# A change to a kernel

A Trainium2 kernel in raw Bass. Each change is traced through the code before it is run; then its result is given, and at the end why.

## The inputs

From the reference program:

~~~python
kernel_name = 'mk_cond_resid_d1_seqx_r4_586c96'
~~~

The reference program's inputs, by name, type and shape:

~~~text
x: float32 [128, 64, 1024]
cond_512: float32 [128, 128]
L0_cond_weights: float32 [4, 64, 64, 3]
L0_cond_biases: float32 [4, 64]
L0_cond_mod_w: float32 [4, 64, 128]
L0_cond_mod_b: float32 [4, 64]
~~~

## The kernel

This version passes the check below. Parts that the changes do not touch are left out, as marked.

~~~python
from contextlib import ExitStack
import concourse.bass as bass
from concourse import mybir
ALU = mybir.AluOpType
ACT = mybir.ActivationFunctionType
F32 = mybir.dt.float32
F32R = mybir.dt.float32r
B = 128
C = 64
NG = 4
NGR = B // NG
NC = NG * C
Q = 2
NQ = B // Q
L2 = 512
XW = L2 + 4
EC = 32
XR = 4
XH = 3
TR = 3
NP = 4
ND = 2
EPS = 1e-8 * (C * 9)
PROLOGUE = [(0, 0), (0, 1), (0, 2), (0, 3), (1, 0), (1, 1), (0, 4), (0, 5), (0, 6)]
FIRST = [[(1, 2), (1, 3)], [(1, 4), (1, 5), (1, 6)], [(2, 0), (2, 1)], [(2, 2), (2, 3)]]
SLOTS = [[(1, 4), (1, 5), (1, 6)], [(2, 0), (2, 1)], [(2, 2)], [(2, 3)]]
def units_of(b):
    g, i = divmod(b, NG)
    return [(g + d, u) for d, u in (SLOTS if g else FIRST)[i] if g + d < NGR]
ORDER = PROLOGUE + [x for b in range(B) for x in units_of(b)]
PLACE = {x: n for n, x in enumerate(ORDER)}
def build(nc, xin, xe, cw, a2, b1, q3, ed, wt, mwt, bb, st, eye, out):
    with ExitStack() as ctx:
        def sb(name, shape, dt=F32):
            return ctx.enter_context(nc.sbuf_tensor(name, shape, dt))
        def sem(name):
            return ctx.enter_context(nc.semaphore(name))
        X = sb("X", [128, XR, Q, XW])
        xh = sb("xh", [128, XH, Q, XW], F32R)
        xl = sb("xl", [128, XH, Q, XW], F32R)
        T = sb("T", [128, TR, Q, L2])
        Wf = sb("Wf", [128, 2, 5, 128])
        W = sb("W", [128, 2, 5, 2, 2, 2, 128], F32R)
        Gf = sb("Gf", [128, 2, 4, 128])
        Gh = sb("Gh", [128, 2, 4, 128], F32R)
        Gl = sb("Gl", [128, 2, 3, 128], F32R)
        Q2f = sb("Q2f", [128, 2, 3, 128])
        Q2h = sb("Q2h", [128, 2, 3, 128], F32R)
        Q2l = sb("Q2l", [128, 2, 2, 128], F32R)
        Q3f = sb("Q3f", [128, 2, 2, 128])
        Q3h = sb("Q3h", [128, 2, 2, 128], F32R)
        Q3l = sb("Q3l", [128, 2, 128], F32R)
        ID = sb("ID", [128, 2, 128])
# ... lines 54 to 62 left out
        E = sb("E", [128, 4, 3, 128])
        BB = sb("BB", [128, 2, 4])
        EYE = sb("EYE", [128, C])
        S = sb("S", [128, 4, B])
        AA = sb("AA", [128, 4, B])
        DD = sb("DD", [128, 4, B])
        RR = sb("RR", [128, 4, B])
# ... lines 70 to 77 left out
        cv = sb("cv", [128, B])
# ... lines 79 to 81 left out
        XE = sb("XE", [128, B, 9])
        EP = sb("EP", [128, B, 4])
        ZE = sb("ZE", [128, EC, 8])
        Y = sb("Y", [128, EC, 14])
        U = sb("U", [128, EC, 12])
        HH = sb("HH", [128, EC, 12])
        b1s = sb("b1s", [128, 14, C])
        Tw = T[0:64].rearrange("p s q k -> p (s q k)")
        WT = Tw[:, 0:768].rearrange("p (l t m) -> p l t m", l=4, t=3)
        SQ = Tw[:, 768:2304].rearrange("p (l t m) -> p l t m", l=4, t=3)
        flat = lambda t, a, e: t[:].rearrange("p a b -> p (a b)")[:, a:e]
        flat3 = lambda t, a, e: t[:].rearrange("p a v b -> p (a v b)")[:, a:e]
        MW = flat3(Gf, 0, 512).rearrange("p (l m) -> p l m", l=4)
        ST = flat3(Gf, 512, 512 + B)
        b1p = flat3(Wf, 0, 14 * C)
        b1w = flat(b1s, 0, 14 * C)
        XS = flat(b1s, 0, 9 * EC).rearrange("p (b n) -> p b n", n=9)
        XB = flat(b1s, 9 * EC, 18 * EC).rearrange("p (b n) -> p b n", n=9)
        Y1 = flat(AA, 0, 13 * EC).rearrange("p (b n) -> p b n", n=13)
        Y2 = flat(RR, 0, 12 * EC).rearrange("p (b n) -> p b n", n=12)
        def psum(name):
            return ctx.enter_context(nc.psum_tensor(name, [128, 512], F32))
        po = [psum("po0"), psum("po1")]
        pg = [psum(f"pg{i}") for i in range(NP)]
        pe_ = psum("pe")
        ps = psum("ps")
        s_in = {n: sem("i_" + n) for n in ("mwt", "st", "bb", "wt", "q3", "a2", "cw", "b1", "ed", "xe", "eye")}
        s_x = [sem(f"x{i}") for i in range(XR)]
        s_st = [sem(f"st{i}") for i in range(TR)]
        s_w = [sem("w0"), sem("w1")]
        s_xh, s_xl = sem("xh"), sem("xl")
        s_o, s_t, s_fin = sem("o"), sem("t"), sem("fin")
        s_c, s_ce = sem("c"), sem("ce")
        s_q3f, s_q3h, s_q3l = sem("q3f"), sem("q3h"), sem("q3l")
        s_q2h, s_q2l, s_gh, s_gl, s_wh, s_wl = (sem(n) for n in ("q2h", "q2l", "gh", "gl", "wh", "wl"))
        s_id = sem("id")
        s_e, s_ed = sem("e"), sem("ed")
        s_a2, s_cl, s_b1d = sem("a2l"), sem("cl"), sem("b1d")
        s_pp, s_ch, s_one, s_ms, s_sq, s_ss, s_sc, s_k0, s_b1, s_bs = (
            sem(n) for n in ("pp", "ch", "one", "ms", "sq", "ss", "sc", "k0", "b1", "bs"))
        SC_S, SC_SQ2, SC_A2, SC_D32, SC_A, SC_K1, SC_D, SC_K2, SC_K3, SC_CV = range(1, 11)
        K_A2, K_C, K_B1, K_B1D = 1, 2, 3, 4
        r32 = lambda ap: ap.bitcast(F32)
        def bc(ap, n):
            return ap.unsqueeze(2).to_broadcast([ap.shape[0], ap.shape[1], n])
        def bc2(ap, n):
            return ap.rearrange("p (a b) -> p a b", a=2).unsqueeze(2).to_broadcast([ap.shape[0], 2, n * C, 2])
        def split_mm(eng, o, wh_, wl_, rh, rl, first, last):
            eng.matmul(o, wh_, rh, start=first, stop=False)
            eng.matmul(o, wh_, rl, start=False, stop=False)
            return eng.matmul(o, wl_, rh, start=False, stop=last)
        def lone_mm(eng, o, wh_, wl_, r, first, last):
            eng.matmul(o, wh_, r, start=first, stop=False)
            return eng.matmul(o, wl_, r, start=False, stop=last)
        def lone_low(eng, h, f):
            return eng.tensor_tensor(h, f, r32(h), ALU.subtract)
        gs = lambda ap, g: ap[:, g * NG:(g + 1) * NG]
        bank = lambda ap, v: ap[:, 0:256 * v].rearrange("p (a v m) -> p a v m", a=2, v=v)
        cols = lambda ap: ap.rearrange("p a (m b) -> p a m b", b=2) if len(ap.shape) == 3 else ap.rearrange(
            "p a v (m b) -> p a (v m) b", b=2)
        cnt = lambda g, u: PLACE[g, u] + 1
        q3b = lambda: q3s[:].rearrange("p v o -> p (v o)").unsqueeze(2).to_broadcast([128, 2 * C, 2])
        q3d = lambda g, a: D32[:, g * NG + 2 * a:g * NG + 2 * a + 2].unsqueeze(1).to_broadcast([128, 2 * C, 2])
        edge_at = {}
        for k in range(4):
            edge_at[(0, k)] = (0, k)
        for c in range(1, B // EC):
            for k in range(4):
                edge_at[(EC // NG * c - 5 + k, 3)] = (c, k)
        lo, hi = slice(0, 64), slice(64, 128)
        block = ctx.enter_context(nc.Block())
        @block.sync
        def _(sp):
            for n, dst, src in (("mwt", MW, mwt.rearrange("p (l m) -> p l m", l=4)),
                                ("b1", b1w[:, 2 * C:6 * C], b1),
                                ("bb", BB[:], bb.rearrange("p (k l) -> p k l", k=2)),
                                ("q3", q3s[:], q3.rearrange("p (k o) -> p k o", k=2)),
                                ("eye", EYE[:], eye)):
                sp.dma_start(dst, src).then_inc(s_in[n], 16)
            def load(n):
                if n >= XR:
                    sp.wait_ge(s_xl, n - XR + 1)
                sp.dma_start(X[:, n % XR], xin[n * Q:(n + 1) * Q].rearrange("b p k -> p b k")
                             ).then_inc(s_x[n % XR], 16)
            def store(n):
                sp.wait_ge(s_fin, n + 1)
                sp.dma_start(out[n * Q:(n + 1) * Q].rearrange("b p k -> p b k"), T[:, n % TR]
                             ).then_inc(s_st[n % TR], 16)
            def cross(g, part):
                w = r32(W[:, g % 2])
                a, e = (0, 2) if part == 0 else (2, 5)
                f = min(e, 4)
                sp.wait_ge(s_wh, 2 * g + part + 1)
                sp.wait_ge(s_wl, 2 * g + part + 1)
                sp.dma_start(w[hi, a:e, :, :, 1], w[lo, a:e, :, :, 0]).then_inc(s_w[g % 2], 16)
                sp.dma_start(w[lo, a + 1:f + 1, :, :, 1], w[hi, a:f, :, :, 0]).then_inc(s_w[g % 2], 16)
            for n in range(XR):
                load(n)
            sp.dma_start(XE[:], xe).then_inc(s_in["xe"], 16)
            cross(0, 0)
            cross(0, 1)
            for g in range(NGR):
                n = NG // Q * g
                if n + XR < NQ:
                    load(n + XR)
                if n:
                    store(n - 1)
                if n + 1 + XR < NQ:
                    load(n + 1 + XR)
                if g + 1 < NGR:
                    cross(g + 1, 0)
                    cross(g + 1, 1)
                store(n)
            store(NQ - 1)
            for i in range(TR):
                sp.wait_ge(s_st[i], 16 * len(range(i, NQ, TR)))
        @block.tensor
        def _(pe):
            def conv(b):
                g, i = divmod(b, NG)
                n, q = divmod(b, Q)
                if i == 0:
                    pe.wait_ge(s_wh, 2 * g + 2)
                    pe.wait_ge(s_wl, 2 * g + 2)
                    pe.wait_ge(s_w[g % 2], 2 * 16 * ND * (g // 2 + 1))
                if q == 0:
                    pe.wait_ge(s_xh, n + 1)
                    pe.wait_ge(s_xl, n + 1)
                if b >= 2:
                    pe.wait_ge(s_t, b - 1)
                for j in range(5):
                    w = [W[:, g % 2, j, t, i // 2].rearrange("p r (o b) -> p (r o) b", b=2)[:, :, i % 2] for t in range(2)]
                    m = split_mm(pe, po[b % 2][:, :], w[0], w[1], xh[:, n % XH, q, j:j + L2], xl[:, n % XH, q, j:j + L2],
                                 j == 0, j == 4)
                m.then_inc(s_o, 1)
            def unit(g, u):
                n = PLACE[g, u]
                o = [bank(pg[n % NP], 1)[:, :, 0]] if u in (1, 6) else [bank(pg[n % NP], 2)[:, :, v] for v in range(2)]
                if n >= NP:
                    pe.wait_ge(s_ce, n - NP + 1)
                def a_(o, p, d, first, last):
                    w = [t[:, 256 * p + 128 * d:256 * p + 128 * d + 128] for t in (A2h, A2l)]
                    if p == 0:
                        return split_mm(pe, o, *w, Q3h[:, :, 0], Q3l[:], first, last)
                    return lone_mm(pe, o, *w, Q3h[:, :, 1], first, last)
                def b_(o, v, p, first, last):
                    if p < 2:
                        w = [t[:, 2 * v - p + 1].rearrange("p r i -> p (r i)") for t in (B1h, B1l)]
                        return split_mm(pe, o, *w, Q2h[:, :, p], Q2l[:, :, p], first, last)
                    w = [t[:, v - 1].rearrange("p r i -> p (r i)") for t in (B1dh, B1dl)]
                    return lone_mm(pe, o, *w, Q2h[:, :, 2], first, last)
                def c_(o, v, p, first, last):
                    d = v - p
                    if p < 3:
                        return split_mm(pe, o, Ch[:, d, :], Cl[:, d, :], Gh[:, :, p], Gl[:, :, p], first, last)
                    return lone_mm(pe, o, Ch[:, 2 + d, :], Cl[:, 2 + d, :], Gh[:, :, 3], first, last)
                if u == 0:
                    pe.wait_ge(s_q3h, g + 1)
                    pe.wait_ge(s_q3l, 2 * g + 2)
                    a_(o[0], 0, 0, True, True)
                    a_(o[1], 0, 1, True, False)
                    m = a_(o[1], 1, 0, False, True)
                elif u == 1:
                    m = a_(o[0], 1, 1, True, True)
                elif u == 2:
                    pe.wait_ge(s_q2h, 2 * g + 2)
                    pe.wait_ge(s_q2l, 2 * g + 2)
                    b_(o[0], 0, 0, True, False)
                    b_(o[0], 0, 1, False, True)
                    b_(o[1], 1, 0, True, False)
                    b_(o[1], 1, 1, False, False)
                    if g == 0:
                        pe.wait_ge(s_b1d, 1)
                    m = b_(o[1], 1, 2, False, True)
                elif u == 3:
                    b_(o[0], 2, 0, True, False)
                    b_(o[0], 2, 1, False, False)
                    b_(o[0], 2, 2, False, True)
                    m = b_(o[1], 3, 2, True, True)
                elif u == 4:
                    pe.wait_ge(s_gh, 2 * g + 1)
                    pe.wait_ge(s_gl, 3 * g + 1)
                    c_(o[0], 0, 0, True, True)
                    c_(o[1], 1, 0, True, False)
                    m = c_(o[1], 1, 1, False, True)
                elif u == 5:
                    pe.wait_ge(s_gh, 2 * g + 2)
                    pe.wait_ge(s_gl, 3 * g + 3)
                    c_(o[0], 2, 1, True, False)
                    c_(o[0], 2, 2, False, True)
                    c_(o[1], 3, 2, True, False)
                    m = c_(o[1], 3, 3, False, True)
                else:
                    m = c_(o[0], 4, 3, True, True)
                m.then_inc(s_c, 1)
            def edge(c, k):
                pe.wait_ge(s_ed, 5 * c + k + 1)
                if k == 0:
                    for t in range(3):
                        m = pe.matmul(pe_[:, 0:7 * EC], E[:, 0, t, :], XS[:, :, t:t + 7], start=t == 0, stop=t == 2)
                elif k == 1:
                    pe.matmul(pe_[:, 0:7 * EC], E[:, 1, 0, :], ZE[:, :, 1:8], start=True, stop=False)
                    pe.matmul(pe_[:, 0:7 * EC], E[:, 1, 2, :], ZE[:, :, 0:7], start=False, stop=True)
                    m = pe.matmul(pe_[:, 7 * EC:13 * EC], E[:, 1, 1, :], ZE[:, :, 1:7], start=True, stop=True)
                elif k == 2:
                    for t in range(3):
                        m = pe.matmul(pe_[:, 0:10 * EC], E[:, 2, t, :], U[:, :, t:t + 10], start=t == 0, stop=t == 2)
                else:
                    for t in range(3):
                        m = pe.matmul(pe_[:, 0:4 * EC], E[:, 3, t, :], XB[:, :, t:t + 7:2], start=t == 0, stop=t == 2)
                m.then_inc(s_e, 1)
# ... lines 293 to 297 left out
            def energy(l):
                o = pe_[:, 0:128] if l == 2 else ps[:, l * 128:l * 128 + 128]
                for t in range(3):
                    m = pe.matmul(o, SQ[:, l, t], tmp[0:64, l, :], start=t == 0, stop=t == 2)
                return m
# ... lines 303 to 329 left out
            for b in range(B):
                for x in units_of(b):
                    unit(*x)
                conv(b)
                if divmod(b, NG) in edge_at:
                    edge(*edge_at[divmod(b, NG)])
        @block.scalar
        def _(act):
            for n, dst, src in (("st", ST, st), ("wt", WT, wt.rearrange("p (l t m) -> p l t m", l=4, t=3)),
                                ("a2", A2f[:], a2), ("cw", Cf[:], cw.rearrange("p (d m) -> p d m", d=4)),
                                ("ed", E[:], ed.rearrange("p (l t m) -> p l t m", l=4, t=3))):
                act.dma_start(dst, src).then_inc(s_in[n], 16)
            def x_high(n):
                act.wait_ge(s_x[n % XR], 16 * (n // XR + 1))
                if n >= XH:
                    act.wait_ge(s_o, Q * (n - XH + 1))
                act.copy(xh[:, n % XH], X[:, n % XR]).then_inc(s_xh, 1)
            def t_out(b):
                n = b // Q
                act.wait_ge(s_o, b + 1)
                if b % Q == 0 and n >= TR:
                    act.wait_ge(s_st[n % TR], 16 * (n // TR))
                act.activation(T[:, n % TR, b % Q], po[b % 2][:, :], ACT.Identity,
                               bias=cv[:, b:b + 1], scale=DD[:, 3, b:b + 1]).then_inc(s_t, 1)
            def q3_high(g):
                act.wait_ge(s_q3f, g + 1)
                if g:
                    act.wait_ge(s_c, cnt(g - 1, 1))
                act.copy(Q3h[:], Q3f[:]).then_inc(s_q3h, 1)
            def high(g, u):
                act.wait_ge(s_ce, cnt(g, u))
                if u < 2:
                    v = slice(0, 2) if u == 0 else slice(2, 3)
                    if g:
                        act.wait_ge(s_c, cnt(g - 1, 3))
                    act.copy(Q2h[:, :, v], Q2f[:, :, v]).then_inc(s_q2h, 1)
                elif u < 4:
                    v = slice(0, 2) if u == 2 else slice(2, 4)
                    if g:
                        act.wait_ge(s_c, cnt(g - 1, 6))
                    act.copy(Gh[:, :, v], Gf[:, :, v]).then_inc(s_gh, 1)
                else:
                    v = slice(0, 2) if u == 4 else slice(2, 5)
                    if g >= 2:
                        act.wait_ge(s_o, NG * (g - 1))
                    act.copy(W[:, g % 2, v, 0, :, 0].rearrange("p v a m -> p a v m"), Wf[:, :, v]).then_inc(s_wh, 1)
            act.wait_ge(s_one, 1)
            act.activation(one[:], one[:], ACT.Sqrt)
# ... lines 378 to 381 left out
            act.wait_ge(s_in["a2"], 16)
            act.copy(A2h[:], A2f[:]).then_inc(s_k0, 1)
            for l in (0, 1):
                act.activation(pairs(l), twice(l), ACT.Square)
# ... lines 386 to 391 left out
            act.wait_ge(s_in["cw"], 16)
            act.copy(Ch[:], Cf[:]).then_inc(s_k0, 1)
            q3_high(0)
            act.wait_ge(s_sc, SC_A)
# ... lines 396 to 398 left out
            act.copy(B1h[:, :, 0, :], b1s[:, 0:11:2, :])
            act.copy(B1h[:, :, 1, :], b1s[:, 2:13:2, :]).then_inc(s_k0, 1)
            high(0, 0)
            high(0, 1)
            for r in range(2):
                p = slice(64 * r, 64 * r + 64)
                for h in range(2):
                    a = 2 + 2 * h + r
                    act.copy(B1dh[p, 0:2, h, :], b1s[p, a:a + 5:4, :])
                m = act.copy(B1dh[p, 2, :, :], b1s[p, 10 + r, :].unsqueeze(1).to_broadcast([64, 2, C]))
            m.then_inc(s_k0, 1)
            q3_high(1)
            x_high(0)
            high(0, 2)
            high(0, 3)
            high(1, 0)
            high(1, 1)
            high(0, 4)
            high(0, 6)
            x_high(1)
            q3_high(2)
            for b in range(B):
                g, i = divmod(b, NG)
                if b == 1:
                    act.wait_ge(s_sc, SC_CV)
                if b:
                    t_out(b - 1)
                if b % Q == 0 and b // Q + 2 < NQ:
                    x_high(b // Q + 2)
                for x in units_of(b):
                    if x[1] != 5:
                        high(*x)
                if i == 3 and g + 3 < NGR:
                    q3_high(g + 3)
            t_out(B - 1)
        @block.gpsimd
        def _(pool):
            pool.memset(one[:], 1.0).then_inc(s_one, 1)
            pool.memset(b1w[:, 0:2 * C], 0.0)
            pool.memset(b1w[:, 6 * C:14 * C], 0.0)
            pool.memset(b1p, 0.0).then_inc(s_ms, 1)
            for d in range(2):
                pool.memset(r32(W[lo, d, 0, :, :, 1]), 0.0)
            for t in (ZE, Y, U, HH):
                m = pool.memset(t[:], 0.0)
            m.then_inc(s_ms, 1)
            pool.wait_ge(s_ms, 2)
            def q3_full(g):
                if g:
                    pool.wait_ge(s_q3h, g)
                    pool.wait_ge(s_q3l, 2 * g)
                for a in range(2):
                    m = pool.tensor_tensor(Q3f[:, a].rearrange("p v (o b) -> p (v o) b", b=2), q3b(), q3d(g, a), ALU.mult)
                m.then_inc(s_q3f, 1)
            def q3_low(g):
                pool.wait_ge(s_q3h, g + 1)
                pool.tensor_tensor(Q3l[:], Q3f[:, :, 0], r32(Q3h[:, :, 0]), ALU.subtract).then_inc(s_q3l, 1)
                pool.wait_ge(s_q3l, 2 * g + 1)
                lone_low(pool, Q3h[hi, :, 1], Q3f[hi, :, 1]).then_inc(s_q3l, 1)
                pool.wait_ge(s_q3l, 2 * g + 2)
            def low(g, u):
                if u == 0:
                    pool.wait_ge(s_q2h, 2 * g + 1)
                    pool.tensor_tensor(Q2l[:], Q2f[:, :, 0:2], r32(Q2h[:, :, 0:2]), ALU.subtract).then_inc(s_q2l, 1)
                elif u == 1:
                    pool.wait_ge(s_q2h, 2 * g + 2)
                    pool.wait_ge(s_q2l, 2 * g + 1)
                    lone_low(pool, Q2h[hi, :, 2], Q2f[hi, :, 2]).then_inc(s_q2l, 1)
                    pool.wait_ge(s_q2l, 2 * g + 2)
                elif u == 2:
                    pool.wait_ge(s_gh, 2 * g + 1)
                    pool.tensor_tensor(Gl[:, :, 0:2], Gf[:, :, 0:2], r32(Gh[:, :, 0:2]), ALU.subtract).then_inc(s_gl, 1)
                elif u == 3:
                    pool.wait_ge(s_gh, 2 * g + 2)
                    pool.tensor_tensor(Gl[:, :, 2], Gf[:, :, 2], r32(Gh[:, :, 2]), ALU.subtract).then_inc(s_gl, 1)
                    pool.wait_ge(s_gl, 3 * g + 2)
                    lone_low(pool, Gh[hi, :, 3], Gf[hi, :, 3]).then_inc(s_gl, 1)
                    pool.wait_ge(s_gl, 3 * g + 3)
            def identity(g):
                if g:
                    pool.wait_ge(s_ce, cnt(g - 1, 5))
                pool.tensor_tensor(cols(ID[:]), EYE[:].unsqueeze(1).unsqueeze(3).to_broadcast([128, 2, C, 2]),
                                   bc2(gs(inv3, g), 1), ALU.mult).then_inc(s_id, 1)
            def finish(n):
                pool.wait_ge(s_t, Q * (n + 1))
                pool.wait_ge(s_ed, 5 * (n * Q // EC) + 5)
                e = T[:, n % TR, :, :]
                pool.tensor_copy(e[:, :, 0:2], EP[:, n * Q:(n + 1) * Q, 0:2])
                pool.tensor_copy(e[:, :, L2 - 2:L2], EP[:, n * Q:(n + 1) * Q, 2:4]).then_inc(s_fin, 1)
            pool.wait_ge(s_k0, K_B1)
            for h in range(2):
                m = pool.tensor_tensor(B1l[:, :, h, :], b1s[:, 2 * h:2 * h + 11:2, :], r32(B1h[:, :, h, :]), ALU.subtract)
            m.then_inc(s_b1, 1)
            q3_full(1)
            q3_low(1)
            pool.tensor_tensor(Cl[:], Cf[:], r32(Ch[:]), ALU.subtract).then_inc(s_cl, 1)
            pool.wait_ge(s_sc, SC_D)
            pool.wait_ge(s_in["eye"], 16)
            identity(0)
            low(1, 0)
            low(1, 1)
            q3_full(2)
            q3_low(2)
            for b in range(B):
                g, i = divmod(b, NG)
                if i == 0 and g + 1 < NGR:
                    identity(g + 1)
                for x in units_of(b):
                    if x[1] < 4:
                        low(*x)
                if i == 2 and g + 3 < NGR:
                    q3_full(g + 3)
                if i == 3 and g + 3 < NGR:
                    q3_low(g + 3)
                if b % Q == 1 and b > Q:
                    finish(b // Q - 1)
            finish(NQ - 1)
        @block.vector
        def _(dve):
            chain = [0]
            def link(ins):
                chain[0] += 1
                ins.then_inc(s_ch, 1)
                dve.wait_ge(s_ch, chain[0])
            def reached(ins):
                ins.then_inc(s_sc, 1)
            tt = dve.tensor_tensor
            bias = lambda l: BB[:, 0, l:l + 1]
            def x_low(n):
                dve.wait_ge(s_xh, n + 1)
                tt(xl[:, n % XH], X[:, n % XR], r32(xh[:, n % XH]), ALU.subtract).then_inc(s_xl, 1)
            def full(g, u):
                n = PLACE[g, u]
                dve.wait_ge(s_c, n + 1)
                src = pg[n % NP]
                if u < 2:
                    if g:
                        dve.wait_ge(s_q2h, 2 * g - 1 + u)
                        dve.wait_ge(s_q2l, 2 * g - 1 + u)
                    if u == 0:
                        m = tt(cols(Q2f[:, :, 0:2]), cols(bank(src, 2)), bc2(gs(D21, g), 2), ALU.mult)
                    else:
                        m = tt(cols(Q2f[:, :, 2]), cols(bank(src, 1)), bc2(gs(D21, g), 1), ALU.mult)
                elif u < 4:
                    if g:
                        dve.wait_ge(s_gh, 2 * g - 3 + u)
                        dve.wait_ge(s_gl, 3 * g - 2 if u == 2 else 3 * g)
                    m = tt(cols(Gf[:, :, 2 * u - 4:2 * u - 2]), cols(bank(src, 2)), bc2(gs(D10c, g), 2), ALU.mult)
                elif u < 6:
                    if g:
                        dve.wait_ge(s_wh, 2 * g - 5 + u)
                    m = tt(cols(Wf[:, :, 2 * u - 8:2 * u - 6]), cols(bank(src, 2)), bc2(gs(S[:, 0], g), 2), ALU.mult)
                    if u == 5:
                        link(m)
                        dve.wait_ge(s_id, g + 1)
                        m = tt(Wf[lo, :, 2], Wf[lo, :, 2], ID[lo], ALU.add)
                else:
                    m = tt(cols(Wf[:, :, 4]), cols(bank(src, 1)), bc2(gs(S[:, 0], g), 1), ALU.mult)
                m.then_inc(s_ce, 1)
            def w_low(g, part):
                v = slice(0, 2) if part == 0 else slice(2, 5)
                dve.wait_ge(s_wh, 2 * g + part + 1)
                w = [W[:, g % 2, v, t, :, 0].rearrange("p v a m -> p a v m") for t in range(2)]
                tt(w[1], Wf[:, :, v], r32(w[0]), ALU.subtract).then_inc(s_wl, 1)
            def edge_in(c):
                cs = slice(c * EC, (c + 1) * EC)
                tt(XS, XE[:, cs, :], bc(S[:, 0, cs], 9), ALU.mult).then_inc(s_ed, 1)
            def edge(c, k):
                cs = slice(c * EC, (c + 1) * EC)
                dve.wait_ge(s_e, 4 * c + k + 1)
                if k == 0:
                    v = Y1[:, :, 0:7]
                    link(tt(v, pe_[:, 0:7 * EC].rearrange("p (b n) -> p b n", n=7), bc(b0z[:, cs], 7), ALU.add))
                    tt(ZE[lo, :, 1:8], v[lo], bc(D10[lo, cs], 7), ALU.mult)
                    tt(ZE[hi, :, 0:7], v[hi], bc(D10[hi, cs], 7), ALU.mult).then_inc(s_ed, 1)
                elif k == 1:
                    v = Y1[:, :, :]
                    tt(v[:, :, 0:7], pe_[:, 0:7 * EC].rearrange("p (b n) -> p b n", n=7),
                       bc(S[:, 1, cs], 7), ALU.mult)
                    link(tt(v[:, :, 7:13], pe_[:, 7 * EC:13 * EC].rearrange("p (b n) -> p b n", n=6),
                            bc(S[:, 1, cs], 6), ALU.mult))
                    for h, o in ((lo, 1), (hi, 0)):
                        dve.tensor_scalar(Y[h, :, o:o + 13:2], v[h, :, 0:7], BB[h, 0, 1:2], None, ALU.add)
                        m = dve.tensor_scalar(Y[h, :, o + 1:o + 12:2], v[h, :, 7:13], BB[h, 0, 1:2], None, ALU.add)
                    link(m)
                    link(tt(Y1[:, :, 0:13], Y[:, :, 1:14], Y[:, :, 0:13], ALU.add))
                    link(tt(Y2[:, :, 0:12], Y1[:, :, 1:13], Y1[:, :, 0:12], ALU.add))
                    link(tt(Y1[:, :, 0:11], Y2[:, :, 1:12], Y2[:, :, 0:11], ALU.add))
                    for h, o in ((lo, 1), (hi, 0)):
                        m = dve.scalar_tensor_tensor(out=U[h, :, o:o + 11], in0=Y1[h, :, 0:11], scalar=0.25,
                                                     in1=bc(S[h, 2, cs], 11), op0=ALU.mult, op1=ALU.mult)
                    m.then_inc(s_ed, 1)
                elif k == 2:
                    v = Y1[:, :, 0:10]
                    link(tt(v, pe_[:, 0:10 * EC].rearrange("p (b n) -> p b n", n=10), bc(DD[:, 2, cs], 10), ALU.mult))
                    for h, o in ((lo, 2), (hi, 0)):
                        m = dve.tensor_scalar(HH[h, :, o:o + 10], v[h], BB[h, 0, 2:3], None, ALU.add)
                    link(m)
                    link(tt(Y1[:, :, 0:11], HH[:, :, 1:12], HH[:, :, 0:11], ALU.add))
                    link(tt(Y2[:, :, 0:10], Y1[:, :, 1:11], Y1[:, :, 0:10], ALU.add))
                    link(tt(Y1[:, :, 0:9], Y2[:, :, 1:10], Y2[:, :, 0:9], ALU.add))
                    dve.scalar_tensor_tensor(out=XB, in0=Y1[:, :, 0:9], scalar=0.125, in1=bc(S[:, 3, cs], 9),
                                             op0=ALU.mult, op1=ALU.mult).then_inc(s_ed, 1)
                else:
                    v = Y1[:, :, 0:4]
                    link(tt(v, pe_[:, 0:4 * EC].rearrange("p (b n) -> p b n", n=4), bc(DD[:, 3, cs], 4), ALU.mult))
                    for h, n, x in ((lo, 0, 1), (hi, 2, 4)):
                        for r, d in ((0, lo), (1, hi)):
                            m = dve.scalar_tensor_tensor(
                                out=EP[d, cs, n:n + 2], in0=v[h, :, r:r + 3:2], scalar=BB[h, 0, 3:4],
                                in1=XE[h, cs, x + r:x + r + 3:2], op0=ALU.add, op1=ALU.add)
                    m.then_inc(s_ed, 1)
            def newton(l):
                link(tt(tmp[:, l], RR[:, l], RR[:, l], ALU.mult))
                link(tt(tmp[:, l], tmp[:, l], AA[:, l], ALU.mult))
                link(dve.tensor_scalar(tmp[:, l], tmp[:, l], -0.5, 1.5, ALU.mult, ALU.add))
                link(tt(DD[:, l], tmp[:, l], RR[:, l], ALU.mult))
            psv = ps[:, :].rearrange("p (l b) -> p l b", l=4)
            bsum = [b1w, b1p, 0]
            def static_sums(k):
                for _ in range(k):
                    src, dst, n = bsum
                    a, e = 2 * C, (7 + n) * C
                    tt(dst[:, a:e], src[:, a:e], src[:, a - C:e - C], ALU.add).then_inc(s_bs, 1)
                    dve.wait_ge(s_bs, n + 1)
                    bsum[:] = dst, src, n + 1
# ... lines 625 to 636 left out
            dve.wait_ge(s_k0, K_A2)
            tt(A2l[:], A2f[:], r32(A2h[:]), ALU.subtract).then_inc(s_a2, 1)
            dve.wait_ge(s_ss, 2)
            link(dve.reciprocal(RR[:, 2], RR[:, 2]))
# ... lines 641 to 650 left out
            dve.wait_ge(s_q3h, 1)
            tt(Q3l[:], Q3f[:, :, 0], r32(Q3h[:, :, 0]), ALU.subtract).then_inc(s_q3l, 1)
            lone_low(dve, Q3h[hi, :, 1], Q3f[hi, :, 1]).then_inc(s_q3l, 1)
            static_sums(2)
            full(0, 0)
            full(0, 1)
            dve.wait_ge(s_q2h, 1)
            tt(Q2l[:], Q2f[:, :, 0:2], r32(Q2h[:, :, 0:2]), ALU.subtract).then_inc(s_q2l, 1)
            dve.wait_ge(s_q2h, 2)
            lone_low(dve, Q2h[hi, :, 2], Q2f[hi, :, 2]).then_inc(s_q2l, 1)
            dve.wait_ge(s_k0, K_B1D)
            for r in range(2):
# ... lines 663 to 678 left out
            dve.wait_ge(s_gh, 1)
            tt(Gl[:, :, 0:2], Gf[:, :, 0:2], r32(Gh[:, :, 0:2]), ALU.subtract).then_inc(s_gl, 1)
            dve.wait_ge(s_gh, 2)
            tt(Gl[:, :, 2], Gf[:, :, 2], r32(Gh[:, :, 2]), ALU.subtract).then_inc(s_gl, 1)
            lone_low(dve, Gh[hi, :, 3], Gf[hi, :, 3]).then_inc(s_gl, 1)
            link(dve.reciprocal(RR[:, 3], RR[:, 3]))
            newton(slice(3, 4))
            reached(tt(inv3[:], AA[:, 3], DD[:, 3], ALU.mult))
            full(1, 0)
            full(1, 1)
            dve.tensor_scalar(tmp[:, 1], S[:, 2], bias(1), 2.0, ALU.mult, ALU.mult)
            dve.wait_ge(s_pp, 4)
            link(tt(kt[lo], pe_[0:64, 0:128], D21[lo], ALU.mult))
            reached(tt(tmp[lo, 1], tmp[lo, 1], kt[lo], ALU.add))
            full(0, 4)
            w_low(0, 0)
            full(0, 5)
            full(0, 6)
            w_low(0, 1)
            x_low(0)
            dve.wait_ge(s_pp, 5)
            link(tt(kt[lo], pe_[0:64, 0:128], DD[lo, 2, :], ALU.mult))
            link(dve.tensor_scalar(kt[lo], kt[lo], BB[lo, 0, 2:3], None, ALU.add))
            reached(tt(tmp[lo, 3], kt[lo], S[lo, 3, :], ALU.mult))
            link(tt(b0z[:], AA[:, 0], DD[:, 0], ALU.mult))
            tt(D10[:], DD[:, 0], DD[:, 1], ALU.mult)
            dve.tensor_scalar(b0z[:], b0z[:], bias(0), None, ALU.mult)
            dve.wait_ge(s_pp, 6)
            link(tt(cv[lo], pe_[0:64, 0:128], DD[lo, 3, :], ALU.mult))
            link(dve.tensor_scalar(cv[lo], cv[lo], BB[lo, 0, 3:4], None, ALU.add))
            reached(dve.tensor_copy(cv[hi], cv[lo]))
            x_low(1)
            dve.wait_ge(s_in["xe"], 16)
            dve.wait_ge(s_ms, 2)
            edge_in(0)
            for b in range(B):
                g, i = divmod(b, NG)
                if b % Q == 0 and b // Q + 2 < NQ:
                    x_low(b // Q + 2)
                for x in units_of(b):
                    full(*x)
                if (x := units_of(b)) and x[0][1] == 4:
                    w_low(x[0][0], 0)
                    w_low(x[0][0], 1)
                if (g, i) in edge_at:
                    c, k = edge_at[g, i]
                    edge(c, k)
                    if k == 3 and c + 1 < B // EC:
                        edge_in(c + 1)
def layouts(x, cond_512, w, bia, mw, mb):
    import numpy as np
    f = np.float32
    B, C, L = x.shape
    xp = np.zeros((B, C, L + 8), f); xp[:, :, 4:L + 4] = x
    xin = np.ascontiguousarray(xp.reshape(B, C, L // 2 + 4, 2).transpose(0, 3, 1, 2)).reshape(B, 128, L // 2 + 4)
    xe = np.concatenate([xp[:, :, 3:12], xp[:, :, L - 4:L + 5]], axis=1).transpose(1, 0, 2)
    cw = np.zeros((2, C, 4, 2, C), f)
    for d in range(2):
        for r in range(2):
            for h in range(2):
                t = 2 * d + h - r
                if 0 <= t < 3: cw[r, :, d, h, :] = w[0, :, :, t]
                if 2 * d + h < 3: cw[r, :, 2 + d, h, :] = w[0, :, :, 2 * d + h]
    a2 = np.zeros((2, C, 8, C), f)
    for s in range(4):
        a2[:, :, 4 + s, :] = w[2, :, :, min(s, 2)]
    for s in range(4):
        for r in range(2):
            if 0 <= s - r < 3: a2[r, :, s, :] = w[2, :, :, s - r]
    b1 = np.zeros((2, C, 4, C), f)
    for s in range(4):
        for r in range(2):
            if 0 <= s - r < 3: b1[r, :, s, :] = w[1, :, :, 2 - (s - r)].T
    q3 = np.zeros((2, C, 2, C), f)
    for p in range(2):
        for r in range(2):
            q3[r, :, p, :] = w[3, :, :, min(2 * p + r, 2)].T
    ed = np.zeros((2, C, 4, 3, 2, C), f)
    for s in range(2):
        ed[s, :, :, :, s, :] = w.transpose(2, 0, 3, 1)
        ed[s, :, 1, :, s, :] = w[1].transpose(0, 2, 1)
    wt = w.transpose(2, 0, 3, 1)
    mwt = np.stack([mw.transpose(2, 0, 1)] * 2, axis=2)
    bb = np.stack([bia.T, mb.T], axis=1)
    bb = np.concatenate([bb, bb], axis=0)
    out = dict(xin=xin, xe=xe, cw=cw.reshape(128, 512), a2=a2.reshape(128, 512), b1=b1.reshape(128, 4 * 64),
               q3=q3.reshape(128, 128), ed=ed.reshape(128, 12 * 128), wt=wt.reshape(64, 12 * 64),
               mwt=mwt.reshape(128, 512), bb=bb.reshape(128, 8), st=cond_512.T, eye=np.eye(128, C, dtype=f))
    return {k: np.ascontiguousarray(v) for k, v in out.items()}
_ORDER = ["xin", "xe", "cw", "a2", "b1", "q3", "ed", "wt", "mwt", "bb", "st", "eye"]
def kernel(x, cond_512, L0_cond_weights, L0_cond_biases, L0_cond_mod_w, L0_cond_mod_b):
    import numpy as np
    import concourse.bacc as bacc
    from concourse.bass_utils import run_bass_kernel_spmd
    d = layouts(*(np.asarray(a) for a in (x, cond_512, L0_cond_weights, L0_cond_biases, L0_cond_mod_w,
                                          L0_cond_mod_b)))
    nc = bacc.Bacc("TRN2", target_bir_lowering=False, num_devices=1)
    arrays = {f"in_{n}": d[n] for n in _ORDER}
    args = [nc.dram_tensor(f"in_{n}", d[n].shape, F32, kind="ExternalInput").ap() for n in _ORDER]
    out = nc.dram_tensor("out_0", (B, 128, L2), F32, kind="ExternalOutput").ap()
    build(nc, *args, out)
    r = run_bass_kernel_spmd(nc, [arrays], core_ids=[0])
    o = r.results[0]["out_0"].reshape(B, 2, C, L2).transpose(0, 2, 3, 1).reshape(B, C, 2 * L2)
    return np.ascontiguousarray(o)
~~~

## The check

Each version is built for the chip and then run in the instruction-level simulator with its race detector on. The run must end, and the outputs must be finite and agree with the reference within bounds. A version can fail by a data race, a semaphore race, a deadlock, NaN or inf, wrong values, a read of memory that it has not written, or a refusal by the build. The simulator fills memory that was never written with NaN and refuses most reads of bytes that still belong to an earlier tile. The race detector takes semaphore waits and drains, with what follows from them, as order. Queue order serves between TensorE's matmuls and transposes, except in the row-tile case below; on another engine it does not order a compute instruction's write after an earlier compute instruction's read, whatever the distance. It also counts as data races, when nothing orders them, two engines on one PSUM bank and 32-partition quadrant, reads included; two matmuls from different row tiles of one tiling mode into one bank and quadrant; and two Pool instructions in which different Q7 cores both read or both write the same 16 partitions, the cores being counted from each operand's start partition. A wait on an engine's compute instruction covers its earlier compute instructions. Most reads of SBUF or PSUM bytes last written under another tensor's name are refused, padding included.

## Change 1, to the kernel above

~~~diff
--- before.py
+++ after.py
@@ -13,10 +13,11 @@
 Q = 2
 NQ = B // Q
 L2 = 512
-XW = L2 + 4
+HW = L2 // 2 + 2
+XW = 3 * HW
 EC = 32
-XR = 4
-XH = 3
+XR = 3
+XH = 2
 TR = 3
 NP = 4
 ND = 2
@@ -38,9 +39,13 @@
         X = sb("X", [128, XR, Q, XW])
         xh = sb("xh", [128, XH, Q, XW], F32R)
         xl = sb("xl", [128, XH, Q, XW], F32R)
+        M = sb("M", [128, 2, 256])
         T = sb("T", [128, TR, Q, L2])
         Wf = sb("Wf", [128, 2, 5, 128])
         W = sb("W", [128, 2, 5, 2, 2, 2, 128], F32R)
+        Vf = sb("Vf", [128, 3, 128])
+        V = sb("V", [128, 2, 2, 2, 2, 128], F32R)
+        Vx = sb("Vx", [128, 2, 128], F32R)
         Gf = sb("Gf", [128, 2, 4, 128])
         Gh = sb("Gh", [128, 2, 4, 128], F32R)
         Gl = sb("Gl", [128, 2, 3, 128], F32R)
@@ -104,12 +109,14 @@
         po = [psum("po0"), psum("po1")]
         pg = [psum(f"pg{i}") for i in range(NP)]
         pe_ = psum("pe")
-        ps = psum("ps")
+        pm = psum("pm")
+        ps = pm
         s_in = {n: sem("i_" + n) for n in ("mwt", "st", "bb", "wt", "q3", "a2", "cw", "b1", "ed", "xe", "eye")}
         s_x = [sem(f"x{i}") for i in range(XR)]
         s_st = [sem(f"st{i}") for i in range(TR)]
         s_w = [sem("w0"), sem("w1")]
-        s_xh, s_xl = sem("xh"), sem("xl")
+        s_ab, s_xh, s_xl, s_mm, s_m = sem("ab"), sem("xh"), sem("xl"), sem("mm"), sem("m")
+        s_vf, s_vh, s_vl, s_v = sem("vf"), sem("vh"), sem("vl"), [sem("v0"), sem("v1")]
         s_o, s_t, s_fin = sem("o"), sem("t"), sem("fin")
         s_c, s_ce = sem("c"), sem("ce")
         s_q3f, s_q3h, s_q3l = sem("q3f"), sem("q3h"), sem("q3l")
@@ -147,7 +154,7 @@
             edge_at[(0, k)] = (0, k)
         for c in range(1, B // EC):
             for k in range(4):
-                edge_at[(EC // NG * c - 5 + k, 3)] = (c, k)
+                edge_at[(EC // NG * c - 5 + k, 2)] = (c, k)
         lo, hi = slice(0, 64), slice(64, 128)
         block = ctx.enter_context(nc.Block())
         @block.sync
@@ -161,7 +168,7 @@
             def load(n):
                 if n >= XR:
                     sp.wait_ge(s_xl, n - XR + 1)
-                sp.dma_start(X[:, n % XR], xin[n * Q:(n + 1) * Q].rearrange("b p k -> p b k")
+                sp.dma_start(X[:, n % XR, :, 0:2 * HW], xin[n * Q:(n + 1) * Q].rearrange("b p k -> p b k")
                              ).then_inc(s_x[n % XR], 16)
             def store(n):
                 sp.wait_ge(s_fin, n + 1)
@@ -175,11 +182,19 @@
                 sp.wait_ge(s_wl, 2 * g + part + 1)
                 sp.dma_start(w[hi, a:e, :, :, 1], w[lo, a:e, :, :, 0]).then_inc(s_w[g % 2], 16)
                 sp.dma_start(w[lo, a + 1:f + 1, :, :, 1], w[hi, a:f, :, :, 0]).then_inc(s_w[g % 2], 16)
+            def cross_sums(g):
+                w, v = r32(W[:, g % 2]), r32(V[:, g % 2])
+                sp.wait_ge(s_vh, 2 * g + 2)
+                sp.wait_ge(s_vl, 2 * g + 2)
+                sp.dma_start(v[hi, :, :, 1], v[lo, :, :, 0]).then_inc(s_v[g % 2], 16)
+                sp.dma_start(v[lo, 0, :, 1], w[hi, 0, :, 1, 0]).then_inc(s_v[g % 2], 16)
+                sp.dma_start(v[lo, 1, :, 1], r32(Vx[hi])).then_inc(s_v[g % 2], 16)
             for n in range(XR):
                 load(n)
             sp.dma_start(XE[:], xe).then_inc(s_in["xe"], 16)
             cross(0, 0)
             cross(0, 1)
+            cross_sums(0)
             for g in range(NGR):
                 n = NG // Q * g
                 if n + XR < NQ:
@@ -191,6 +206,7 @@
                 if g + 1 < NGR:
                     cross(g + 1, 0)
                     cross(g + 1, 1)
+                    cross_sums(g + 1)
                 store(n)
             store(NQ - 1)
             for i in range(TR):
@@ -207,13 +223,28 @@
                 if q == 0:
                     pe.wait_ge(s_xh, n + 1)
                     pe.wait_ge(s_xl, n + 1)
-                if b >= 2:
-                    pe.wait_ge(s_t, b - 1)
-                for j in range(5):
-                    w = [W[:, g % 2, j, t, i // 2].rearrange("p r (o b) -> p (r o) b", b=2)[:, :, i % 2] for t in range(2)]
-                    m = split_mm(pe, po[b % 2][:, :], w[0], w[1], xh[:, n % XH, q, j:j + L2], xl[:, n % XH, q, j:j + L2],
-                                 j == 0, j == 4)
-                m.then_inc(s_o, 1)
+                def part(o, blocks, x):
+                    for j, v in enumerate(blocks):
+                        w = [(W[:, g % 2, v, t, i // 2] if v < 5 else V[:, g % 2, v - 5, t]
+                              ).rearrange("p r (o b) -> p (r o) b", b=2)[:, :, i % 2] for t in range(2)]
+                        m = split_mm(pe, o, w[0], w[1], *[t[:, n % XH, q, x + j:x + j + o.shape[1]] for t in (xh, xl)],
+                                     j == 0, j == len(blocks) - 1)
+                    return m
+                if n % 2 == 0:
+                    if b >= 2:
+                        pe.wait_ge(s_t, b - 1)
+                    part(po[b % 2][:, :], (0, 1, 2, 3, 4), 0).then_inc(s_o, 1)
+                    return
+                k = b // NG * 2 + q
+                if q == 0:
+                    pe.wait_ge(s_v[g % 2], 16 * 3 * (g // 2 + 1))
+                pe.wait_ge(s_vl, 2 * g + 2)
+                if k:
+                    pe.wait_ge(s_m, k)
+                part(pm[:, 0:256], (5, 6, 4), HW).then_inc(s_mm, 1)
+                pe.wait_ge(s_t, b - 1)
+                part(po[b % 2][:, 0:256], (0, 2, 4), 0)
+                part(po[b % 2][:, 256:512], (1, 3), 2 * HW).then_inc(s_o, 1)
             def unit(g, u):
                 n = PLACE[g, u]
                 o = [bank(pg[n % NP], 1)[:, :, 0]] if u in (1, 6) else [bank(pg[n % NP], 2)[:, :, v] for v in range(2)]
@@ -340,10 +371,29 @@
                                 ("ed", E[:], ed.rearrange("p (l t m) -> p l t m", l=4, t=3))):
                 act.dma_start(dst, src).then_inc(s_in[n], 16)
             def x_high(n):
-                act.wait_ge(s_x[n % XR], 16 * (n // XR + 1))
+                if n % 2:
+                    act.wait_ge(s_ab, n + 1)
+                else:
+                    act.wait_ge(s_x[n % XR], 16 * (n // XR + 1))
                 if n >= XH:
                     act.wait_ge(s_o, Q * (n - XH + 1))
-                act.copy(xh[:, n % XH], X[:, n % XR]).then_inc(s_xh, 1)
+                w = XW if n % 2 else 2 * HW
+                act.copy(xh[:, n % XH, :, 0:w], X[:, n % XR, :, 0:w]).then_inc(s_xh, 1)
+            def m_out(b):
+                k = b // NG * 2 + b % Q
+                act.wait_ge(s_mm, k + 1)
+                if k >= 2:
+                    act.wait_ge(s_t, b // NG * NG - (2 - b % Q) + 1)
+                act.activation(M[:, k % 2, :], pm[:, 0:256], ACT.Identity,
+                               bias=cv[:, b:b + 1], scale=DD[:, 3, b:b + 1]).then_inc(s_m, 1)
+            def sums_high(g):
+                act.wait_ge(s_vf, g + 1)
+                if g >= 2:
+                    act.wait_ge(s_o, NG * (g - 1))
+                act.copy(V[:, g % 2, :, 0, 0], Vf[:, 0:3:2]).then_inc(s_vh, 1)
+                if g:
+                    act.wait_ge(s_v[(g - 1) % 2], 16 * 3 * ((g - 1) // 2 + 1))
+                act.copy(Vx[:, 0], Vf[:, 1]).then_inc(s_vh, 1)
             def t_out(b):
                 n = b // Q
                 act.wait_ge(s_o, b + 1)
@@ -415,22 +465,25 @@
             high(1, 1)
             high(0, 4)
             high(0, 6)
-            x_high(1)
+            sums_high(0)
             q3_high(2)
             for b in range(B):
                 g, i = divmod(b, NG)
                 if b == 1:
                     act.wait_ge(s_sc, SC_CV)
-                if b:
+                if b and b % NG in (1, 2):
                     t_out(b - 1)
-                if b % Q == 0 and b // Q + 2 < NQ:
-                    x_high(b // Q + 2)
+                if b % Q == 0 and b // Q + 1 < NQ:
+                    x_high(b // Q + 1)
                 for x in units_of(b):
                     if x[1] != 5:
                         high(*x)
+                    if x[1] == 6:
+                        sums_high(x[0])
+                if i >= 2:
+                    m_out(b)
                 if i == 3 and g + 3 < NGR:
                     q3_high(g + 3)
-            t_out(B - 1)
         @block.gpsimd
         def _(pool):
             pool.memset(one[:], 1.0).then_inc(s_one, 1)
@@ -443,6 +496,13 @@
                 m = pool.memset(t[:], 0.0)
             m.then_inc(s_ms, 1)
             pool.wait_ge(s_ms, 2)
+            def x_parts(n):
+                pool.wait_ge(s_x[n % XR], 16 * (n // XR + 1))
+                x = X[:, n % XR]
+                pool.tensor_tensor(x[:, :, 2 * HW:3 * HW], x[:, :, 1:HW + 1], x[:, :, HW:2 * HW], ALU.subtract
+                                   ).then_inc(s_ab, 1)
+                pool.wait_ge(s_ab, n)
+                pool.tensor_tensor(x[:, :, 0:HW], x[:, :, 0:HW], x[:, :, HW:2 * HW], ALU.subtract).then_inc(s_ab, 1)
             def q3_full(g):
                 if g:
                     pool.wait_ge(s_q3h, g)
@@ -483,8 +543,9 @@
                 pool.wait_ge(s_t, Q * (n + 1))
                 pool.wait_ge(s_ed, 5 * (n * Q // EC) + 5)
                 e = T[:, n % TR, :, :]
-                pool.tensor_copy(e[:, :, 0:2], EP[:, n * Q:(n + 1) * Q, 0:2])
-                pool.tensor_copy(e[:, :, L2 - 2:L2], EP[:, n * Q:(n + 1) * Q, 2:4]).then_inc(s_fin, 1)
+                a, z, d = (0, 255, 256) if n % 2 else (0, L2 - 2, 1)
+                pool.tensor_copy(e[:, :, a:a + d + 1:d], EP[:, n * Q:(n + 1) * Q, 0:2])
+                pool.tensor_copy(e[:, :, z:z + d + 1:d], EP[:, n * Q:(n + 1) * Q, 2:4]).then_inc(s_fin, 1)
             pool.wait_ge(s_k0, K_B1)
             for h in range(2):
                 m = pool.tensor_tensor(B1l[:, :, h, :], b1s[:, 2 * h:2 * h + 11:2, :], r32(B1h[:, :, h, :]), ALU.subtract)
@@ -497,12 +558,15 @@
             identity(0)
             low(1, 0)
             low(1, 1)
+            x_parts(1)
             q3_full(2)
             q3_low(2)
             for b in range(B):
                 g, i = divmod(b, NG)
                 if i == 0 and g + 1 < NGR:
                     identity(g + 1)
+                if i == 1 and g + 1 < NGR:
+                    x_parts(b // Q + 3)
                 for x in units_of(b):
                     if x[1] < 4:
                         low(*x)
@@ -526,7 +590,20 @@
             bias = lambda l: BB[:, 0, l:l + 1]
             def x_low(n):
                 dve.wait_ge(s_xh, n + 1)
-                tt(xl[:, n % XH], X[:, n % XR], r32(xh[:, n % XH]), ALU.subtract).then_inc(s_xl, 1)
+                w = XW if n % 2 else 2 * HW
+                tt(xl[:, n % XH, :, 0:w], X[:, n % XR, :, 0:w], r32(xh[:, n % XH, :, 0:w]), ALU.subtract).then_inc(s_xl, 1)
+            def t_out(b):
+                n, q = divmod(b, Q)
+                k = b // NG * 2 + q
+                dve.wait_ge(s_m, k + 1)
+                dve.wait_ge(s_o, b + 1)
+                if q == 0 and n >= TR:
+                    dve.wait_ge(s_st[n % TR], 16 * (n // TR))
+                dve.scalar_tensor_tensor(out=T[:, n % TR, q].rearrange("p (e k) -> p e k", e=2),
+                                         in0=po[b % 2][:, :].rearrange("p (e k) -> p e k", e=2),
+                                         scalar=DD[:, 3, b:b + 1],
+                                         in1=M[:, k % 2, :].unsqueeze(1).to_broadcast([128, 2, 256]),
+                                         op0=ALU.mult, op1=ALU.add).then_inc(s_t, 1)
             def full(g, u):
                 n = PLACE[g, u]
                 dve.wait_ge(s_c, n + 1)
@@ -560,6 +637,16 @@
                 dve.wait_ge(s_wh, 2 * g + part + 1)
                 w = [W[:, g % 2, v, t, :, 0].rearrange("p v a m -> p a v m") for t in range(2)]
                 tt(w[1], Wf[:, :, v], r32(w[0]), ALU.subtract).then_inc(s_wl, 1)
+            def sums(g):
+                dve.wait_ge(s_ce, cnt(g, 5))
+                if g:
+                    dve.wait_ge(s_vh, 2 * g)
+                tt(Vf[:], Wf[:, 1, 0:3], Wf[:, 1, 1:4], ALU.add).then_inc(s_vf, 1)
+            def sums_low(g):
+                dve.wait_ge(s_vh, 2 * g + 1)
+                tt(V[:, g % 2, :, 1, 0], Vf[:, 0:3:2], r32(V[:, g % 2, :, 0, 0]), ALU.subtract).then_inc(s_vl, 1)
+                dve.wait_ge(s_vh, 2 * g + 2)
+                tt(Vx[hi, 1], Vf[hi, 1], r32(Vx[hi, 0]), ALU.subtract).then_inc(s_vl, 1)
             def edge_in(c):
                 cs = slice(c * EC, (c + 1) * EC)
                 tt(XS, XE[:, cs, :], bc(S[:, 0, cs], 9), ALU.mult).then_inc(s_ed, 1)
@@ -694,8 +781,10 @@
             w_low(0, 0)
             full(0, 5)
             full(0, 6)
+            sums(0)
             w_low(0, 1)
             x_low(0)
+            sums_low(0)
             dve.wait_ge(s_pp, 5)
             link(tt(kt[lo], pe_[0:64, 0:128], DD[lo, 2, :], ALU.mult))
             link(dve.tensor_scalar(kt[lo], kt[lo], BB[lo, 0, 2:3], None, ALU.add))
@@ -707,30 +796,37 @@
             link(tt(cv[lo], pe_[0:64, 0:128], DD[lo, 3, :], ALU.mult))
             link(dve.tensor_scalar(cv[lo], cv[lo], BB[lo, 0, 3:4], None, ALU.add))
             reached(dve.tensor_copy(cv[hi], cv[lo]))
-            x_low(1)
             dve.wait_ge(s_in["xe"], 16)
             dve.wait_ge(s_ms, 2)
             edge_in(0)
             for b in range(B):
                 g, i = divmod(b, NG)
-                if b % Q == 0 and b // Q + 2 < NQ:
-                    x_low(b // Q + 2)
+                if i in (3, 0) and b:
+                    t_out(b - 1)
                 for x in units_of(b):
                     full(*x)
-                if (x := units_of(b)) and x[0][1] == 4:
-                    w_low(x[0][0], 0)
-                    w_low(x[0][0], 1)
+                    if x[1] == 5:
+                        sums(x[0])
+                    if x[1] == 6:
+                        w_low(x[0], 0)
+                        w_low(x[0], 1)
+                        sums_low(x[0])
+                if b % Q == 0 and b // Q + 1 < NQ:
+                    x_low(b // Q + 1)
                 if (g, i) in edge_at:
                     c, k = edge_at[g, i]
                     edge(c, k)
                     if k == 3 and c + 1 < B // EC:
                         edge_in(c + 1)
+            t_out(B - 1)
 def layouts(x, cond_512, w, bia, mw, mb):
     import numpy as np
     f = np.float32
     B, C, L = x.shape
     xp = np.zeros((B, C, L + 8), f); xp[:, :, 4:L + 4] = x
-    xin = np.ascontiguousarray(xp.reshape(B, C, L // 2 + 4, 2).transpose(0, 3, 1, 2)).reshape(B, 128, L // 2 + 4)
+    xin = xp.reshape(B // 4, 2, 2, C, L // 2 + 4, 2).transpose(0, 1, 2, 5, 3, 4).copy()
+    xin[:, 1] = xin[:, 1].reshape(B // 4, 2, 2, C, HW, 2).transpose(0, 1, 2, 3, 5, 4).reshape(B // 4, 2, 2, C, 2 * HW)
+    xin = xin.reshape(B, 128, 2 * HW)
     xe = np.concatenate([xp[:, :, 3:12], xp[:, :, L - 4:L + 5]], axis=1).transpose(1, 0, 2)
     cw = np.zeros((2, C, 4, 2, C), f)
     for d in range(2):
@@ -778,5 +874,7 @@
     out = nc.dram_tensor("out_0", (B, 128, L2), F32, kind="ExternalOutput").ap()
     build(nc, *args, out)
     r = run_bass_kernel_spmd(nc, [arrays], core_ids=[0])
-    o = r.results[0]["out_0"].reshape(B, 2, C, L2).transpose(0, 2, 3, 1).reshape(B, C, 2 * L2)
+    o = r.results[0]["out_0"].reshape(B // 4, 2, 2, 2, C, L2).copy()
+    o[:, 1] = o[:, 1].reshape(B // 4, 2, 2, C, 2, L2 // 2).transpose(0, 1, 2, 3, 5, 4).reshape(B // 4, 2, 2, C, L2)
+    o = o.transpose(0, 1, 2, 4, 5, 3).reshape(B, C, 2 * L2)
     return np.ascontiguousarray(o)
~~~

### Trace

1. The diff, hunk by hunk.
- Constants: XW 516 becomes 774 (HW=258), XR=3, XH=2.
- SBUF: M, Vf, V and Vx are added. PSUM: `pm` replaces `ps`, an alias, so there are still 8 banks.
- Semaphores: s_ab, s_mm, s_m, s_vf, s_vh, s_vl and s_v[2] are new.
- Edge convolutions move from i=3 to i=2.
- SP: loads fill 516 columns. `cross_sums` adds three DMAs per group.
- PE: conv for odd n is split into one product in pm and two halves in po.
- ACT: x_high changes its wait and width. m_out and sums_high are new. t_out runs only for b%4 in (1,2), so for images 4g and 4g+1.
- Pool: x_parts is new and finish indexes differently.
- DVE: t_out for images 4g+2 and 4g+3, plus sums and sums_low. x_low moves.
- Host: input and output layouts.

2. Arithmetic. With x0 and x1 the even and odd columns, pm holds (W0+W1)x1[k] + (W2+W3)x1[k+1] + W4x1[k+2]. Adding W0, W2, W4 on x0-x1 gives the even output. Adding W1, W3 on x0[k+1]-x1[k] gives the odd one. Columns read are 0..257, 258..515 and 516..772, all written. The host reorderings match, and finish takes columns 0, 256 and 255, 511, which are outputs 0, 1 and 510, 511.

3. V. `Vf` = W0+W1, W1+W2, W2+W3 for a=1, and odd n has i//2=1. V r=1 hi copies V r=0 lo. V r=1 lo is W0's hi half for block 0 and Vx hi for block 1. That is the same shift `cross` makes, with W0's predecessor zero. Every byte of V is written before conv(2), which waits `s_v[g%2]` at 48.

4. Reuse of V, Vx and Vf. Does sums_high(2) overwrite V[0] too early? It waits s_o 4, and conv(2) had waited s_v[0], so matmuls and DMAs are done. Vx is guarded by `act.wait_ge(s_v[(g - 1) % 2], ...)`. Vf is rewritten by DVE after its own reads in sums_low(g-1), but `dve.wait_ge(s_ce, cnt(g, 5))` waits on a later DVE instruction and so covers them. Wf blocks 0:2: full(1,4) follows the sums(0) read. sums_low(0) waited s_vh 1, which ACT raised after s_vf 1. Covered.

5. X slots. x_parts(1): first subtract raises s_ab to 1, `wait_ge(s_ab, n)` is 1, the second raises 2, and x_high(1) waits 2. For n=3 the values are 3 and 4, and for n=63 they are 63 and 64. load(n) waits s_xl n-2, which follows x_low(n-3) and with it x_high and x_parts. xh and xl have two slots: x_high(n) waits s_o 2(n-1), the end of conv for n-2, and x_low follows s_xh.

6. Deadlock. At b=4g, ACT x_high(2g+1) needs x_parts(2g+1), which Pool runs at b=4g-3 after load(2g+1), SP's first load of group g-1. That needs x_low(2g-2) at b=4g-6. SP's store(2g-1) needs finish at Pool b=4g+1, whose x_parts(2g+3) needs load(2g+3), issued before that store. ACT's sums_high(g+1) at b=4g needs cross_sums(g), issued in SP group g-1. No cycle. The prologue's sums_high(0) meets sums(0) after full(0,6), also open.

7. PSUM and operands. pm is written after `pe.wait_ge(s_m, k)` and read by ACT after s_mm. Earlier uses of ps lie partly in left-out lines. The DVE `scalar_tensor_tensor` has one PSUM input, with M in SBUF: legal. Space: the change adds 14,864 bytes per partition; the total cannot be formed from the print.

8. s_t is now raised by two engines. PE waits `s_t, b - 1` meaning "t_out(0..b-2) done". Are the increments ordered where the engine changes?
- ACT to DVE: DVE t_out(4g+2) waits s_m from m_out(4g+2), which ACT runs after its t_out(4g+1). Ordered.
- DVE to ACT: DVE t_out(4g-1) stands at the start of DVE's b=4g. ACT t_out(4g) at b=4g+1 waits only `s_o, b + 1` and perhaps s_st. conv(4g) needs s_t 4g-1 only, thus t_out(4g-2). So s_o does not imply t_out(4g-1).

9. What else orders it? At ACT's b=4g, high(g+1,4) waits `s_ce, cnt(g, u)`, raised by DVE's full(g+1,4), issued after t_out(4g-1). A wait on it covers the earlier instruction. At b=4, unit (2,4) does this; at b=60, (16,4); at b=120, (31,4).

10. Last group, g=31: `units_of(124)` asks for (32,4), (32,5), (32,6), and `g + d < NGR` drops them. ACT at b=124 does only x_high(63): s_ab 64 and s_o 124. At b=125 t_out(124) waits s_o 125 and s_st[2] at 320, which is store(59), covering t_out up to 119. conv(124) waits s_xl 63 (x_low(62), DVE b=122), weights of b=120, and s_t 123. Nothing reaches DVE's b=124. Hence DVE t_out(123) and ACT t_out(124) are unordered, and either may be increment 124.

11. Consequence: conv(125) waits s_t 124, meant for t_out(123), the reader of po[1]. If ACT's t_out(124) comes first, the wait passes while DVE may still read po[1]. finish(61) at Pool and m_out(127), whose `s_t` wait is also 124, have the same ambiguity; finish(61) could touch T before image 123 is complete. In ordinary timing DVE is likely early, so values may be right, but the order is absent.

12. Weighing. Values, slots, V hand-offs and progress all close. The open fault is s_t at the tail: two engines raise one semaphore without order and a wait can be met by either. The root is the semaphore; the data race on po[1] is its shadow. The forecast is a semaphore race at the wait for 124, with a data race as second candidate.

Verdict before the run: it fails with a semaphore race (chance of passing: 12 in 100).

### Result

The version failed with a semaphore race.

~~~text
SemaphoreRace: Activation (I-7493) increments semaphore 130:t from 124 to 125 and is not ordered after Pool (I-8639)'s wait for it >= 124, which can be met by DVE (I-10480) (incremented it to 124) and also by this update: on hardware the wait may pass after either.
~~~

## Trying a fix

Steps 8 to 11 found this. In the message, Activation's 124 to 125 is `t_out(124)`, DVE's 124 is `t_out(123)`, and Pool's wait for 124 is `finish(61)`. ACT's `t_out(4g)` needs an explicit wait on DVE's `t_out(4g-1)`; one there serves Pool, PE and ACT waiters alike.

~~~diff
--- before.py
+++ after.py
@@ -398,4 +398,6 @@
                 n = b // Q
                 act.wait_ge(s_o, b + 1)
+                if b and b % NG == 0:
+                    act.wait_ge(s_t, b)
                 if b % Q == 0 and n >= TR:
                     act.wait_ge(s_st[n % TR], 16 * (n // TR))
~~~

Before increment 125 ACT now waits for all 124 earlier ones, so 125 is ordered after the increments that every wait for 124 counts. The change from ACT to DVE is already ordered by s_m. The wait needs DVE's `t_out(4g-1)`, which depends only on earlier ACT work, so no cycle appears. A fault that the first one hid, perhaps near left-out lines, is the remaining risk. Chance of passing: 86 in 100.

The patched version passed the check.

The pass confirms the missing order: ACT's new wait puts image 4g behind image 4g-1, so the fault is cured (not run on a chip). Earlier groups already had that order through `s_ce`; at the tail, `t_out(124)` can no longer run before `t_out(123)` has finished. The forecast's "depends only on earlier ACT work" is false: DVE's `t_out` also has `dve.wait_ge(s_o, b + 1)`, raised by PE. A semaphore for each engine would serve too.

## Why change 1 failed

A wait for a count names no producer, so an increment that it does not count, and that could meet it in place of one that it counts, has to be ordered after the wait, or after the increments that it counts. The message reports the breach: the increment to 125 is not ordered after Pool's wait, and "the wait may pass after either". Before the change ACT made every `t_out` update, in program order.

A chip could be harmed if DVE lags (not run): T could be edited before image 123 is written, and `conv(125)` could overwrite `po[1]` while DVE reads it. The engines are unsynchronised except by semaphores.

The trace in hindsight. Steps 8 to 11 decided it: the two-engine semaphore, the hidden order through `s_ce`, and its loss in the last group. Recounted: `finish(61)` 2·62=124, `m_out(127)` 124-1+1=124, `s_st[2]` 16·20=320, `s_ab` 64, added space 14,864 bytes; all hold. Step 1 is false in "Edge convolutions move from i=3 to i=2": only chunks 1 to 3 move; chunk 0 stays at `(0, k)`. Step 11 is false in giving `m_out(127)` the same ambiguity: its `s_mm` 64 follows `conv(126)`, which waited `s_xl` 64, and DVE's `x_low(63)` stands after `t_out(123)`; `conv(126)` also waited `s_t` 125 before `conv(127)` raised `s_mm` to 64, so both updates are in before its `s_t` wait. The passing run settles the doubts of step 7 on `ps` aliasing `pm`, which leaned on left-out lines, and on space, as far as the check goes. The possible race on `po[1]` in step 11 is absent from the patched version: `conv(125)` still waits `s_t` 124, and ACT can no longer supply that count before DVE's `t_out(123)`.

To carry over. When a change splits the producers of one counting semaphore between engines, check at each hand-over that the increment which a wait does not count is ordered after the wait, or after the increments which it counts, and repeat this for the last group, where guards such as `g + d < NGR` drop the work that carried the order.
